# A change to a kernel

A Trainium2 kernel in raw Bass. Each change is traced through the code before it is run; then its result is given, and at the end why.

## The inputs

From the reference program:

~~~python
kernel_name = 'mk_recurrent_d1_jaxref_r8_2c53a2'
~~~

The reference program's inputs, by name, type and shape:

~~~text
L0_attn_x: float32 [1, 2048, 128]
L0_attn_Wv: float32 [128, 128]
L0_attn_Wk: float32 [128, 128]
L0_attn_Wq: float32 [128, 128]
L0_attn_Wo: float32 [128, 128]
L0_attn_bo: float32 [128]
L0_ffn_Wqkv: float32 [6, 128, 3072]
L0_ffn_q_scale: float32 [6, 64]
L0_ffn_k_scale: float32 [6, 64]
L0_ffn_Wo: float32 [6, 1024, 128]
L0_ffn_ln_g: float32 [6, 128]
L0_ffn_ln_b: float32 [6, 128]
L0_ffn_W1: float32 [6, 128, 682]
L0_ffn_b1: float32 [6, 682]
L0_ffn_W2: float32 [6, 341, 128]
L0_ffn_b2: float32 [6, 128]
~~~

## The kernel

This version passes the check below. Parts that the changes do not touch are left out, as marked.

~~~python
from contextlib import ExitStack
import numpy as np
import concourse.bass as bass
from concourse import mybir
F32 = mybir.dt.float32
F32R = mybir.dt.float32r
BF16 = mybir.dt.bfloat16
ALU = mybir.AluOpType
ACT = mybir.ActivationFunctionType
AX = mybir.AxisListType
P = 128
SEQ = 2048
DIM = 128
TILES = SEQ // P
BANK = 512
# ... lines 16 to 20 left out
RING = 3
ROUND = 4 * (4 * TILES + 2)
LEAD = 20
PSLOTS = 8
PVLAG = 2
VCOL = 32
DEPTH = 6
NH = 16
HD = 64
PAIRS = NH // 2
WIN = 32
NWIN = P // WIN
KEYS = 2 * WIN
INNER = NH * HD
FF = int(DIM * 4 * 2 / 3)
FFT = 3
FFL = FF - (FFT - 1) * P
STEPS = DEPTH * TILES
EPS = 1e-5
LAST = 5
def need(eng, sem, value):
    if not isinstance(value, int) or value > 0:
        eng.wait_ge(sem, value)
def layer_of(n):
    l = n // TILES if isinstance(n, int) else (n >> 4)
    return l if isinstance(n, int) else l.with_bounds(min_val=0, max_val=DEPTH - 1)
# ... lines 47 to 52 stand in the diff
        return persistent.enter_context(nc.sbuf_tensor(name, shape, dt))
# ... lines 54 to 60 stand in the diff
            wout = ctx.enter_context(nc.sbuf_tensor("wout", [P, DIM], F32))
# ... lines 62 to 70 stand in the diff
            return ctx.enter_context(nc.sbuf_tensor(name, shape, dt))
        def sem(name):
            return ctx.enter_context(nc.semaphore(name))
        xin = sb("xin", [P, TILES, DIM])
        xc = sb("xc", [P, TILES, DIM])
        sq = sb("sq", [P, TILES, DIM])
        mean = sb("mean", [P, TILES])
        std = sb("std", [P, TILES])
        rstd = sb("rstd", [P, TILES])
        w = sb("w_in", [P, 3, DIM])
        split = sb("split", [P, 4, SEQ], F32R)
        ps = ctx.enter_context(nc.psum_tensor("psA", [P, 8, BANK], F32))
        x_in, w_in, cst_in, stored = sem("x_in"), sem("w_in_s"), sem("cst_in"), sem("stored")
        v_sum, v_mean, v_xc, v_var, v_rstd, v_xn = (sem(f"v_{n}") for n in ("sum", "mean", "xc", "var", "rstd", "xn"))
        a_sq, p_xt, a_xt, p_qk, v_hi, v_lo, p_v, a_v = (
            sem(n) for n in ("a_sq", "p_xt", "a_xt", "p_qk", "v_hi", "v_lo", "p_v", "a_v"))
        g_zero, a_std = sem("g_zero"), sem("a_std")
        block = ctx.enter_context(nc.Block())
        @block.sync
        def _(sp):
            sp.dma_start(xin[:], x[0].rearrange("(t p) d -> p t d", p=P)).then_inc(x_in, 16)
            sp.dma_start(ident[:], eye).then_inc(cst_in, 16)
            for n, src in enumerate((wq, wk, wv)):
                sp.dma_start(w[:, n, :], src).then_inc(w_in, 16)
            sp.dma_start(wout[:], wo).then_inc(cst_in, 16)
            sp.dma_start(bout[:], bo.rearrange("(d a) -> d a", a=1)).then_inc(cst_in, 16)
            for n in range(4):
                sp.wait_ge(v_hi if n % 2 == 0 else v_lo, 4 * (n // 2 + 1))
                sp.dma_start(scratch[n], split[:, n, :].bitcast(F32)).then_inc(stored, 16)
            sp.wait_ge(stored, 64)
        @block.gpsimd
        def _(pool):
            pool.memset(X[:, 0:1], 0.0).then_inc(g_zero, 1)
# ... lines 104 to 129 left out
        def _(act):
            act.wait_ge(v_xc, 1)
            act.activation(sq[:], xc[:], ACT.Square).then_inc(a_sq, 1)
            act.wait_ge(v_rstd, 1)
            act.activation(std[:], rstd[:], ACT.Sqrt).then_inc(a_std, 1)
            for c in range(4):
                act.wait_ge(p_xt, c + 1)
                act.activation(X[:, 1 + c * BANK:1 + (c + 1) * BANK], ps[:, c, :], ACT.Copy).then_inc(a_xt, 1)
            for c in range(4):
                act.wait_ge(p_v, c + 1)
                act.activation(vtok[:, 4 * c:4 * c + 4, :], ps[:, c, :].rearrange("p (t d) -> p t d", t=4),
                               ACT.Copy).then_inc(a_v, 1)
# ... lines 142 to 178 left out
def stage_b(nc, scratch, max_scratch, ident, vtok, otok):
    WARM = 20
    TOTAL = GH * TILES
    with ExitStack() as ctx:
        def sb(name, shape, dt=F32):
            return ctx.enter_context(nc.sbuf_tensor(name, shape, dt))
        def pb(name, shape):
            return ctx.enter_context(nc.psum_tensor(name, shape, F32))
        def sem(name):
            return ctx.enter_context(nc.semaphore(name))
# ... lines 189 to 192 left out
        prob = sb("prob", [P, PSLOTS, SEQ])
        part = sb("part", [P, 2, TILES, 4])
# ... lines 195 to 207 left out
        p_exp, a_exp, p_pv, a_oacc, p_ot, v_rden = (
            sem(n) for n in ("p_exp", "a_exp", "p_pv", "a_oacc", "p_otr", "v_rdenB"))
        slots = ring_slots()
        LOADS = 9
        block = ctx.enter_context(nc.Block())
# ... lines 213 to 252 left out
        def _(pool):
            pool.memset(zero2[:].bitcast(F32), 0.0).then_inc(g_init, 1)
            pool.memset(vs[:], 0.0).then_inc(g_init, 1)
            pool.wait_ge(g_init, 2)
            pool.memset(vs[:, :, :, GD:GD + 1], 1.0).then_inc(g_init, 1)
            pool.wait_ge(g_init, 3)
            def values(h, b):
                pool.tensor_copy(vs[:, b, :, 0:GD], vtok[:, :, bass.ds(h * GD, GD)]).then_inc(g_vs, 1)
            values(0, 0)
            values(1, 1)
            with pool.Fori(1, GH // 2) as hh:
                for b in range(2):
                    pool.wait_ge(p_pv, TILES * (hh * 2 + b - 1))
                    values(hh * 2 + b, b)
# ... lines 267 to 306 left out
            def step(w, k, lead):
                if not (isinstance(w, int) and w + LEAD >= TOTAL):
                    reduce_tile(w + LEAD, k + LEAD, lead)
                if k % TILES == PVLAG and k > PVLAG:
                    finish_head(lead * 4 + (k // TILES - 1), k // TILES - 1)
                if k % TILES == MAXSTEP and k < TOTAL - TILES:
                    split_max(lead * 4 + (k // TILES + 1), k // TILES + 1)
# ... lines 314 to 317 left out
            def step(w, k, lead):
                for half in range(2):
                    act.wait_ge(p_exp, w * 2 + half + 1)
                    if k >= PSLOTS:
                        act.wait_ge(p_pv, lead * (4 * TILES) + (k - PSLOTS + 1))
                    act.activation(prob[:, k % PSLOTS, half * 2 * BANK:(half + 1) * 2 * BANK],
                                   ps_exp[:, half, :], ACT.Exp, scale=GD ** -0.5).then_inc(a_exp, 1)
                if k % TILES == 1 and k > 1:
                    save_o(lead * 4 + (k // TILES - 1), k > TILES + 1)
# ... lines 327 to 334 left out
        def _(pe):
# ... lines 336 to 386 left out
            def step(w, k, lead):
                ahead = not (isinstance(w, int) and w + LEAD >= TOTAL)
                if ahead:
                    max_scores(w + LEAD, k + LEAD, 0, lead)
                    max_scores(w + LEAD, k + LEAD, 1, lead)
                exp_scores(w, k, 0)
                exp_scores(w, k, 1)
                if ahead:
                    max_scores(w + LEAD, k + LEAD, 2, lead)
                    max_scores(w + LEAD, k + LEAD, 3, lead)
                if k >= PVLAG:
                    value_products(w, k)
                if k % TILES == PVLAG and k > PVLAG:
                    turn_o(lead * 4 + (k // TILES - 1), k // TILES - 1, lead)
                if k % TILES == MAXSTEP and k < TOTAL - TILES:
                    turn_max(lead * 4 + (k // TILES + 1), k // TILES + 1, lead)
            walk(pe, step)
# ... lines 404 to 417 stand in the diff
                last = pe.transpose(ps[:, t // 4, t % 4 * P:(t % 4 + 1) * P], otok[:, t, :], ident[:])
                if t % 4 == 3:
                    last.then_inc(p_t, 1)
            for c in range(4):
                pe.wait_ge(a_t, c + 1)
                pe.matmul(ps[:, 4 + c, :], wout[:], ot[:, c * BANK:(c + 1) * BANK],
                          start=True, stop=True).then_inc(p_w, 1)
        @block.scalar
        def _(act):
            for c in range(4):
                act.wait_ge(p_t, c + 1)
                act.activation(ot[:, c * BANK:(c + 1) * BANK], ps[:, c, :], ACT.Copy).then_inc(a_t, 1)
        @block.vector
        def _(dve):
            for c in range(4):
# ... lines 433 to 446 stand in the diff
        scales = sb("scales", [P, DEPTH, 4, HD])
        gcol = sb("gcol", [P, DEPTH])
        bcol = sb("bcol", [P, DEPTH])
        b2col = sb("b2col", [P, DEPTH])
        b1col = sb("b1col", [P, 2, FFT, DEPTH])
        rope_sb = sb("rope_sb", [P, TILES, 4, HD])
        cscale = sb("cscale", [P, 1])
        mask_f = sb("mask_f", [P, 2, KEYS])
        mask_b = sb("mask_b", [P, 2, KEYS], BF16)
        ident_b = sb("ident_b", [P, P], BF16)
        mean_w = sb("mean_w", [P, P])
# ... lines 458 to 463 stand in the diff
        rot2 = sb("rot2", [P, 2, INNER])
        rotn = sb("rotn", [P, 2, INNER])
# ... lines 466 to 479 stand in the diff
        pT = sb("pT", [P, PAIRS, P])
        on = sb("on", [P, INNER])
# ... lines 482 to 493 stand in the diff
        w_qkv, w_o, w_1, w_2, vmoved = sem("w_qkv"), sem("w_o"), sem("w_1"), sem("w_2"), sem("vmoved")
        g_memset, v_memset, v_cst = sem("g_memset"), sem("v_memset"), sem("v_cst")
# ... lines 496 to 518 stand in the diff
        def upto(value):
# ... lines 520 to 533 stand in the diff
                    sp.dma_start(wo_sb[s * HD:(s + 1) * HD], src[s]).then_inc(w_o, 16)
            def load_1(l):
                for a in range(2):
                    sp.dma_start(w1_sb[:, a, 0:FF], lw1[l, :, a * FF:(a + 1) * FF]).then_inc(w_1, 16)
            def load_2(l):
                for j in range(FFT):
                    rows = P if j < FFT - 1 else FFL
                    sp.dma_start(w2_sb[0:rows, j, :], lw2[l, j * P:j * P + rows, :]).then_inc(w_2, 16)
            def move_v(n, r, first=False):
# ... lines 543 to 549 left out
                for s in range(2):
                    half = slice(s * PAIRS * HD, (s + 1) * PAIRS * HD)
                    row = s * KEYS
                    dst = vwin[:].rearrange("p c s q d -> p c s (q d)")
                    sp.dma_start(dst[row:row + WIN, 0:1, s, :], prev[P - WIN:P, :, half]).then_inc(vmoved, 16)
                    sp.dma_start(dst[row + WIN:row + KEYS, 0:1, s, :], cur[0:WIN, :, half]).then_inc(vmoved, 16)
# ... lines 556 to 566 stand in the diff
                sp.wait_ge(p_a, l * TILES)
                load_1(l)
                move_v(l * TILES + 2, 2)
                sp.wait_ge(p_w2, l * TILES)
                load_2(l)
# ... lines 572 to 593 stand in the diff
        def _(pool):
            pool.dma_start(rope_sb[:], rope).then_inc(cst, 16)
            pool.dma_start(cscale[:], carry_scale).then_inc(cst, 16)
            pool.dma_start(mask_f[:], mask).then_inc(cst, 16)
            pool.memset(vwin[:], 0.0).then_inc(g_memset, 1)
# ... lines 599 to 601 left out
            pool.wait_ge(par, NPAR * 16)
            pool.wait_ge(v_memset, 4)
            def shift(dst, src, t, before, done, n):
                at = t * P
                pool.tensor_copy(dst[0:P // 2, :], src[0:P // 2, bass.ds(at + 1, P)])
                for s_before, value in before:
                    need(pool, s_before, value)
                pool.tensor_copy(dst[P // 2:P, :], src[P // 2:P, bass.ds(at, P)]).then_inc(done, 1)
# ... lines 610 to 622 stand in the diff
                        pool.tensor_tensor(rot[:, part], rot[:, part], rot2[:, part], ALU.add).then_inc(add, 1)
# ... lines 624 to 630 stand in the diff
                        pool.tensor_tensor(rotn[:, part].rearrange("p (h d) -> p h d", d=HD),
                                           rot[:, part].rearrange("p (h d) -> p h d", d=HD),
                                           rnorm[:, part].unsqueeze(2).broadcast_to([P, NH, HD]),
                                           ALU.mult).then_inc(mul, 1)
                if (n := on_tile(i, 3)) is not None:
# ... lines 636 to 648 stand in the diff
            dve.memset(w1_sb[:], 0.0).then_inc(v_memset, 1)
            dve.memset(w2_sb[:], 0.0).then_inc(v_memset, 1)
            dve.memset(eps[:], EPS)
            dve.memset(kT[:], 0.0).then_inc(v_memset, 1)
            dve.memset(mean_w[:], 1.0 / DIM).then_inc(v_memset, 1)
            dve.wait_ge(cst, 48)
            dve.tensor_copy(mask_b[:], mask_f[:]).then_inc(v_cst, 1)
            dve.tensor_copy(ident_b[:], ident[:]).then_inc(v_cst, 1)
            dve.wait_ge(par, NPAR * 16)
            dve.wait_ge(g_memset, 3)
            def rotate(part, ps):
# ... lines 660 to 664 left out
                for a, b in ((0, half), (half, 0)):
                    last = dve.tensor_tensor(r2[:, :, a:a + half], x3[:, :, b:b + half],
                                             tab[:, 2 * part + 1, a:a + half].unsqueeze(1)
                                             .broadcast_to([P, NH, half]), ALU.mult)
                return last
            def sum_squares(part, n, squares, s_sum):
# ... lines 671 to 688 stand in the diff
                    cols = bass.ds((n & (TILES - 1)) * P + 1, P)
                    dve.scalar_tensor_tensor(out=X[:, cols], in0=small[0][:, 0:P], scalar=b2col[:, bass.ds(l, 1)],
                                             in1=Y[:, cols], op0=ALU.add, op1=ALU.add).then_inc(v_x, 1)
                if (n := on_tile(i, 0)) is not None:
                    dve.wait_ge(a_sqk, n + 1)
                    need(dve, g_mulk, n)
                    rotate(1, big[1]).then_inc(v_k, 1)
# ... lines 696 to 702 stand in the diff
                    dve.tensor_reduce(den[:], prob[:].rearrange("p (h k) -> p h k", k=KEYS), AX.X,
# ... lines 704 to 735 stand in the diff
                    dve.wait_ge(p_pv, n + 1)
                    dve.wait_ge(v_rden, n + 1)
                    need(dve, p_ot, n)
                    dve.tensor_tensor(on[:].rearrange("p (h d) -> p h d", d=HD),
                                      big[2][:].rearrange("p (h d) -> p h d", d=HD),
                                      rden[:].unsqueeze(2).broadcast_to([P, NH, HD]), ALU.mult).then_inc(v_on, 1)
                if (n := on_tile(i, 4)) is not None:
                    l = layer_of(n)
                    dve.wait_ge(p_a, n + 1)
                    dve.wait_ge(a_gelu, n + 1)
# ... lines 746 to 755 stand in the diff
            for l in range(DEPTH):
                half = HD // 2
                for k, vec in ((0, lqs), (2, lks)):
                    row = vec[l].rearrange("(o d) -> o d", o=1)
                    act.dma_start(scales[:, l, k, :], row.broadcast_to([P, HD])).then_inc(par, 16)
# ... lines 761 to 766 left out
            for l in range(DEPTH):
                for a in range(2):
                    for j in range(FFT):
                        rows = P if j < FFT - 1 else FFL
                        src = lb1[l, a * FF + j * P:a * FF + j * P + rows].rearrange("(d o) -> d o", o=1)
# ... lines 772 to 785 stand in the diff
                    act.activation(sq[:, 0], big[0][:], ACT.Square).then_inc(a_sqq, 1)
                if (n := on_tile(i, 3)) is not None:
                    act.wait_ge(p_ot, n + 1)
                    need(act, p_wo, n)
                    copy(oT[:].rearrange("p q t -> p (q t)"), big[2][:]).then_inc(a_oT, 1)
                if (n := on_tile(i, 0)) is not None:
                    act.wait_ge(p_k, n + 1)
                    need(act, v_ssk, n)
                    act.activation(sq[:, 1], big[1][:], ACT.Square).then_inc(a_sqk, 1)
                if (n := on_tile(i, 1)) is not None:
                    act.wait_ge(p_tk, n + 1)
                    act.wait_ge(a_carry, n + 1)
                    for s in range(2):
                        rows = slice(s * HD, (s + 1) * HD)
                        last = copy(kT[rows, :, s, WIN:WIN + P], big[2][rows].rearrange("p (q t) -> p q t", t=P))
                    last.then_inc(a_kT, 1)
                if (n := on_tile(i, 2)) is not None:
                    act.wait_ge(p_pt, n + 1)
                    need(act, p_pv, n)
                    copy(pT[:].rearrange("p q t -> p (q t)"), big[0][:]).then_inc(a_pT, 1)
                if (n := on_tile(i, 0)) is not None:
                    act.wait_ge(p_v, n + 1)
                    need(act, vmoved, (n - 2) * (NVM * 16))
                    copy(vtile[:, bass.ds(n & 3, 1), :].rearrange("p o d -> p (o d)"), big[2][:]).then_inc(a_v, 1)
                if (n := on_tile(i, 1)) is not None:
# ... lines 811 to 836 stand in the diff
            pe.wait_ge(v_cst, 2)
            def turn(ps, src):
                for p in range(PAIRS):
# ... lines 840 to 870 stand in the diff
                    turn(big[2], rotn[:, 1]).then_inc(p_tk, 1)
                if (n := on_tile(i, 5)) is not None:
# ... lines 873 to 879 stand in the diff
                    pe.wait_ge(a_exp, n + 1)
# ... lines 881 to 886 stand in the diff
                if (n := on_tile(i, 1)) is not None:
                    need(pe, v_q, upto(i + 1))
                    need(pe, a_pT, i - 1)
                    turn(big[0], rotn[:, 0]).then_inc(p_tq, 1)
                if (n := on_tile(i, 3)) is not None:
                    pe.wait_ge(a_oT, n + 1)
                    pe.wait_ge(w_o, (layer_of(n) + 1) * (NO * 16))
                    need(pe, v_x, n - 1)
                    for p in range(PAIRS):
                        last = pe.matmul(small[0][:, 0:P], wo_sb[:, p, :], oT[:, p, :],
# ... lines 897 to 917 left out
                if (n := on_tile(i, 2)) is not None:
# ... lines 919 to 923 left out
                    for p in range(PAIRS):
                        for c in range(NWIN):
                            rows = slice(c * WIN, (c + 1) * WIN)
                            last = pe.matmul(big[2][rows, p * P:(p + 1) * P], pT[:, p, rows], vwin[:, c, :, p, :],
                                             start=True, stop=True, skip_group_check=True)
                    last.then_inc(p_pv, 1)
                if (n := on_tile(i, 4)) is not None:
                    pe.wait_ge(v_yn, n + 1)
                    pe.wait_ge(w_1, (layer_of(n) + 1) * (N1 * 16))
                    need(pe, v_y, upto(i - 2))
                    for ps, a, done in ((small[1], 1, p_gate), (small[0], 0, p_a)):
                        for j in range(FFT):
                            last = pe.matmul(ps[:, j * P:(j + 1) * P], w1_sb[:, a, j * P:(j + 1) * P], yn[:],
# ... lines 937 to 947 stand in the diff
        ps = ctx.enter_context(nc.psum_tensor("psE", [P, 4, BANK], F32))
        x_in, stored, a_g, v_z, p_z, v_res = (sem(n) for n in ("x_inE", "storedE", "a_g", "v_z", "p_z", "v_res"))
# ... lines 950 to 955 stand in the diff
                sp.wait_ge(v_res, c + 1)
                sp.dma_start(rows[:, 4 * c:4 * c + 4], res[:, 4 * c:4 * c + 4]).then_inc(stored, 16)
            sp.wait_ge(stored, 64)
        @block.scalar
        def _(act):
            for c in range(4):
                act.activation(g[:, c * BANK:(c + 1) * BANK], X[:, 1 + c * BANK:1 + (c + 1) * BANK],
# ... lines 963 to 969 stand in the diff
                dve.tensor_tensor(z[:, cols], att[:, cols], g[:, cols], ALU.mult).then_inc(v_z, 1)
            for c in range(4):
                dve.wait_ge(p_z, c + 1)
                dve.tensor_tensor(res[:, 4 * c:4 * c + 4], ps[:, c, :].rearrange("p (t d) -> p t d", t=4),
                                  xin[:, 4 * c:4 * c + 4], ALU.add).then_inc(v_res, 1)
        @block.tensor
        def _(pe):
            for t in range(TILES):
                if t % 4 == 0:
                    pe.wait_ge(v_z, t // 4 + 1)
                last = pe.transpose(ps[:, t // 4, t % 4 * P:(t % 4 + 1) * P], z[:, t * P:(t + 1) * P], ident[:])
                if t % 4 == 3:
                    last.then_inc(p_z, 1)
# ... lines 983 to 991 left out
    scale = base[None, :] ** power[:, None]
# ... lines 993 to 996 left out
    carry = np.tile(base ** (P / (WIN // 2)), 2).reshape(P, 1).astype(f)
# ... lines 998 to 1019 left out
~~~

## The check

Each version is built for the chip and then run in the instruction-level simulator with its race detector on. The run must end, and the outputs must be finite and agree with the reference within bounds. A version can fail by a data race, a semaphore race, a deadlock, NaN or inf, wrong values, a read of memory that it has not written, or a refusal by the build. The simulator fills memory that was never written with NaN and refuses most reads of bytes that still belong to an earlier tile. The race detector takes semaphore waits and drains, with what follows from them, as order. Queue order serves between TensorE's matmuls and transposes, except in the row-tile case below; on another engine it does not order a compute instruction's write after an earlier compute instruction's read, whatever the distance. It also counts as data races, when nothing orders them, two engines on one PSUM bank and 32-partition quadrant, reads included; two matmuls from different row tiles of one tiling mode into one bank and quadrant; and two Pool instructions in which different Q7 cores both read or both write the same 16 partitions, the cores being counted from each operand's start partition. A wait on an engine's compute instruction covers its earlier compute instructions. Most reads of SBUF or PSUM bytes last written under another tensor's name are refused, padding included.

## Change 1, to the kernel above

~~~diff
--- before.py
+++ after.py
@@ -47,6 +47,7 @@
 def build(nc, x, wv, wk, wq, wo, bo, lqkv, lqs, lks, lwo, lg, lb, lw1, lb1, lw2, lb2,
           rope, carry_scale, mask, eye, out):
     scratch = nc.dram_tensor("split_operands", [4, DIM, SEQ], F32, kind="Internal").ap()
+    att_scratch = nc.dram_tensor("attention", [P, SEQ], F32, kind="Internal").ap()
     max_scratch = nc.dram_tensor("maxima", [2, TILES, P], F32, kind="Internal").ap()
     persistent = ExitStack()
     def keep(name, shape, dt=F32):
@@ -54,7 +55,6 @@
     with persistent:
         ident = keep("ident", [P, P])
         X = keep("X", [P, 1 + SEQ])
-        att = keep("att", [P, SEQ])
         with ExitStack() as ctx:
             vtok = ctx.enter_context(nc.sbuf_tensor("vtok", [P, TILES, DIM], F32))
             otok = ctx.enter_context(nc.sbuf_tensor("otok", [P, TILES, DIM], F32))
@@ -62,9 +62,9 @@
             bout = ctx.enter_context(nc.sbuf_tensor("bout", [P, 1], F32))
             stage_a(nc, x, wq, wk, wv, wo, bo, eye, scratch, ident, X, vtok, wout, bout)
             stage_b(nc, scratch, max_scratch, ident, vtok, otok)
-            stage_c(nc, ident, otok, wout, bout, att)
+            stage_c(nc, ident, otok, wout, bout, att_scratch)
         stage_d(nc, lqkv, lqs, lks, lwo, lg, lb, lw1, lb1, lw2, lb2, rope, carry_scale, mask, ident, X)
-        stage_e(nc, x, ident, X, att, out)
+        stage_e(nc, x, ident, X, att_scratch, out)
 def stage_a(nc, x, wq, wk, wv, wo, bo, eye, scratch, ident, X, vtok, wout, bout):
     with ExitStack() as ctx:
         def sb(name, shape, dt=F32):
@@ -404,14 +404,22 @@
             for w in range(TOTAL, TOTAL + PVLAG):
                 value_products(w, w)
             turn_o(GH - 1, GH - 1, 0)
-def stage_c(nc, ident, otok, wout, bout, att):
+def stage_c(nc, ident, otok, wout, bout, att_scratch):
     with ExitStack() as ctx:
         def sem(name):
             return ctx.enter_context(nc.semaphore(name))
         ot = ctx.enter_context(nc.sbuf_tensor("ot", [P, SEQ], F32))
+        att = ctx.enter_context(nc.sbuf_tensor("att", [P, SEQ], F32))
         ps = ctx.enter_context(nc.psum_tensor("psC", [P, 8, BANK], F32))
-        p_t, a_t, p_w, v_w = sem("p_t"), sem("a_t"), sem("p_w"), sem("v_w")
+        p_t, a_t, p_w, v_w, stored = sem("p_t"), sem("a_t"), sem("p_w"), sem("v_w"), sem("storedC")
         block = ctx.enter_context(nc.Block())
+        @block.sync
+        def _(sp):
+            for c in range(4):
+                cols = slice(c * BANK, (c + 1) * BANK)
+                sp.wait_ge(v_w, c + 1)
+                sp.dma_start(att_scratch[:, cols], att[:, cols]).then_inc(stored, 16)
+            sp.wait_ge(stored, 64)
         @block.tensor
         def _(pe):
             for t in range(TILES):
@@ -433,14 +441,15 @@
                 dve.wait_ge(p_w, c + 1)
                 dve.tensor_scalar(att[:, c * BANK:(c + 1) * BANK], ps[:, 4 + c, :], bout[:, 0:1], None,
                                   ALU.add).then_inc(v_w, 1)
-            dve.wait_ge(v_w, 4)
 def stage_d(nc, lqkv, lqs, lks, lwo, lg, lb, lw1, lb1, lw2, lb2, rope, carry_scale, mask, ident, X):
     with ExitStack() as ctx:
         def sb(name, shape, dt=F32):
             return ctx.enter_context(nc.sbuf_tensor(name, shape, dt))
         def sem(name):
             return ctx.enter_context(nc.semaphore(name))
-        wqkv = sb("wqkv", [P, 2, 3 * INNER])
+        w_hi = sb("w_hi", [P, 2, 3 * INNER], F32R)
+        w_lo = sb("w_lo", [P, 2, 3 * INNER], F32R)
+        w_new = sb("w_new", [P, 4, 3, HD])
         wo_sb = sb("wo_sb", [P, PAIRS, DIM])
         w1_sb = sb("w1_sb", [P, 2, FFT * P])
         w2_sb = sb("w2_sb", [P, FFT, DIM])
@@ -458,6 +467,8 @@
         eps = sb("eps", [P, 1])
         Y = sb("Y", [P, 1 + SEQ])
         xs = sb("xs", [P, P])
+        xs_hi = sb("xs_hi", [P, P], F32R)
+        xs_lo = sb("xs_lo", [P, P], F32R)
         ys = sb("ys", [P, P])
         tab = sb("tab", [P, 4, HD])
         rot = sb("rot", [P, 2, INNER])
@@ -466,14 +477,13 @@
         sq = sb("sqD", [P, 2, INNER])
         ssum = sb("ssum", [P, 2, NH])
         clamped = sb("clamped", [P, 2, NH])
-        norm = sb("norm", [P, 2, NH])
+        lognorm = sb("lognorm", [P, 2, NH])
         rnorm = sb("rnorm", [P, 2, NH])
         qT = sb("qT", [P, PAIRS, P])
         kT = sb("kT", [P, PAIRS, 2, WIN + P])
         vtile = sb("vtile", [P, 4, INNER])
         vwin = sb("vwin", [P, NWIN, 2, PAIRS, HD])
         mx = sb("mx", [P, NH])
-        shifted = sb("shifted", [P, NH * KEYS])
         prob = sb("probD", [P, NH * KEYS])
         den = sb("den", [P, NH])
         rden = sb("rdenD", [P, NH])
@@ -482,12 +492,10 @@
         oT = sb("oT", [P, PAIRS, P])
         yc = sb("yc", [P, P])
         ysq = sb("ysq", [P, P])
-        std = sb("stdD", [P, P])
+        logvar = sb("logvar", [P, P])
         rstd = sb("rstdD", [P, P])
-        yn0 = sb("yn0", [P, P])
         yn = sb("yn", [P, P])
         gate = sb("gate", [P, FFT, P])
-        hid = sb("hid", [P, FFT, P])
         big = [ctx.enter_context(nc.psum_tensor(f"big{n}", [P, 2 * BANK], F32)) for n in range(3)]
         small = [ctx.enter_context(nc.psum_tensor(f"small{n}", [P, BANK], F32)) for n in range(2)]
         par, cst = sem("par"), sem("cst")
@@ -496,23 +504,27 @@
         (p_tq, p_tk, p_ot, p_q, p_mu, p_k, p_wo, p_v, p_var, p_pt, p_gate, p_a, p_s, p_pv, p_w2) = (
             sem(f"p_{n}") for n in ("tq", "tk", "otD", "q", "mu", "k", "wo", "vD", "var", "pt", "gate", "a", "s",
                                     "pvD", "w2"))
-        (a_carry, a_qT, a_kT, a_oT, a_sqq, a_sqk, a_v, a_norm, a_std, a_pT, a_gelu, a_exp) = (
-            sem(f"a_{n}") for n in ("carry", "qT", "kT", "oT", "sqq", "sqk", "vD", "norm", "stdD", "pT", "gelu", "expD"))
-        (v_q, v_yc, v_ysq, v_ssq, v_k, v_ssk, v_clamp, v_rk, v_y, v_rstd, v_yn0, v_yn, v_hid, v_max, v_sub,
+        (a_carry, a_qT, a_kT, a_oT, a_sqq, a_sqk, a_v, a_lnn, a_lnv, a_rnorm, a_rstd, a_pT, a_gelu, a_exp) = (
+            sem(f"a_{n}") for n in ("carry", "qT", "kT", "oT", "sqq", "sqk", "vD", "lnn", "lnv", "rnorm", "rstdD", "pT", "gelu", "expD"))
+        (v_q, v_yc, v_ysq, v_ssq, v_k, v_ssk, v_clamp, v_y, v_xhi, v_whi, v_yn0, v_yn, v_hid, v_max, v_sub,
          v_on, v_den, v_rden, v_x) = (
-            sem(f"v_{n}") for n in ("q", "yc", "ysq", "ssq", "k", "ssk", "clamp", "rk", "y", "rstdD", "yn0",
+            sem(f"v_{n}") for n in ("q", "yc", "ysq", "ssq", "k", "ssk", "clamp", "y", "xhi", "whi", "yn0",
                                     "yn", "hid", "max", "sub", "on", "den", "rdenD", "x"))
-        (g_addq, g_mulq, g_addk, g_mulk, g_xs, g_tab, g_ys) = (
-            sem(f"g_{n}") for n in ("addq", "mulq", "addk", "mulk", "xs", "tab", "ys"))
+        (g_addq, g_mulq, g_addk, g_mulk, g_xs, g_xlo, g_wlo, g_tab, g_ys) = (
+            sem(f"g_{n}") for n in ("addq", "mulq", "addk", "mulk", "xs", "xlo", "wlo", "tab", "ys"))
         block = ctx.enter_context(nc.Block())
-        NPAR, NQKV, NO, N1, N2, NVM = 15 * DEPTH, 5, 2, 2, FFT, 10
+        NPAR, NFIRST, NSHARE, NO, N1, N2, NVM = 15 * DEPTH, 5, 2, 2, 2, FFT, 10
         def pipeline(eng, step):
             for i in range(LAST):
                 step(i)
-            with eng.Fori(LAST, STEPS) as i:
-                step(i)
+            for ends in ((LAST, STEPS - TILES), (STEPS - TILES, STEPS)):
+                with eng.Fori(*ends) as i:
+                    step(i, ends[1] < STEPS)
             for i in range(STEPS, STEPS + LAST):
-                step(i)
+                step(i, False)
+        def share(w, l, t):
+            w = w[:, bass.ds(l & 1, 1), :].rearrange("f o (a t d) -> f (o a) t d", a=3, d=HD)
+            return w[:, :, bass.ds(t, 1), :].rearrange("f a o d -> f a (o d)")
         def on_tile(i, lag):
             n = i - lag
             return None if isinstance(n, int) and not 0 <= n < STEPS else n
@@ -520,14 +532,13 @@
             return min(value, STEPS) if isinstance(value, int) else value
         @block.sync
         def _(sp):
-            def load_qkv(l):
-                whole = wqkv[:, bass.ds(l & 1, 1), :].rearrange("f o d -> f (o d)")
+            def load_first():
                 for part in range(2):
-                    src = lqkv[l, :, part * INNER:(part + 1) * INNER].rearrange("f (s p d) -> f s p d", s=2, d=HD)
-                    dst = whole[:, part * INNER:(part + 1) * INNER].rearrange("f (p s d) -> f s p d", s=2, d=HD)
+                    src = lqkv[0, :, part * INNER:(part + 1) * INNER].rearrange("f (s p d) -> f s p d", s=2, d=HD)
+                    dst = rot[:, part].rearrange("f (p s d) -> f s p d", s=2, d=HD)
                     for s in range(2):
                         sp.dma_start(dst[:, s], src[:, s]).then_inc(w_qkv, 16)
-                sp.dma_start(whole[:, 2 * INNER:], lqkv[l, :, 2 * INNER:]).then_inc(w_qkv, 16)
+                sp.dma_start(rotn[:, 0], lqkv[0, :, 2 * INNER:]).then_inc(w_qkv, 16)
             def load_o(l):
                 src = lwo[l].rearrange("(s p d) n -> s d p n", s=2, d=HD)
                 for s in range(2):
@@ -556,11 +567,9 @@
                     for c in range(1, NWIN):
                         sp.dma_start(dst[row:row + KEYS, c:c + 1, s, :],
                                      cur[WIN * (c - 1):WIN * (c + 1), :, half]).then_inc(vmoved, 16)
-            def layer(l, more):
+            def layer(l):
                 for t in (-1, 0):
                     move_v(l * TILES + t, t & 3)
-                if more:
-                    load_qkv(l + 1)
                 sp.wait_ge(p_wo, l * TILES)
                 load_o(l)
                 move_v(l * TILES + 1, 1)
@@ -572,22 +581,19 @@
                 with sp.Fori(0, 3) as g:
                     for t in range(3, 7):
                         move_v(l * TILES + g * 4 + t, t & 3)
-            load_qkv(0)
+            load_first()
             load_o(0)
             sp.wait_ge(v_memset, 4)
             load_1(0)
             load_2(0)
-            sp.wait_ge(w_qkv, NQKV * 16)
-            load_qkv(1)
             move_v(0, 0, first=True)
             for t in (1, 2):
-                move_v(t, t)
+                move_v(t, t & 3)
             with sp.Fori(0, 3) as g:
                 for t in range(3, 7):
                     move_v(g * 4 + t, t & 3)
-            with sp.Fori(1, DEPTH - 1) as l:
-                layer(l, True)
-            layer(DEPTH - 1, False)
+            with sp.Fori(1, DEPTH) as l:
+                layer(l)
             move_v(STEPS - 1, 3)
             sp.wait_ge(vmoved, NVM * 16 * STEPS)
         @block.gpsimd
@@ -610,13 +616,16 @@
                 pool.wait_ge(done, n + 1)
             def prepare(n, before):
                 t, l = n & (TILES - 1), layer_of(n)
-                need(pool, p_v, n)
+                need(pool, g_xlo, n)
                 shift(xs, X, t, before, g_xs, n)
                 need(pool, v_k, n)
                 src = rope_sb[:, bass.ds(t, 1), :, :].rearrange("p o k d -> p (o k) d")
                 fac = scales[:, bass.ds(l, 1), :, :].rearrange("p o k d -> p (o k) d")
                 pool.tensor_tensor(tab[:], src, fac, ALU.mult).then_inc(g_tab, 1)
-            def step(i):
+                pool.wait_ge(v_xhi, n + 1)
+                need(pool, p_v, n)
+                pool.tensor_tensor(xs_lo[:], xs[:], xs_hi[:].bitcast(F32), ALU.subtract).then_inc(g_xlo, 1)
+            def step(i, split=True):
                 if (n := on_tile(i, 0)) is not None:
                     for part, (done, add) in enumerate(((v_q, g_addq), (v_k, g_addk))):
                         pool.wait_ge(done, n + 1)
@@ -624,7 +633,7 @@
                 if (n := on_tile(i, -1)) is not None:
                     prepare(n, [(g_addk, n)])
                 if (n := on_tile(i, 0)) is not None:
-                    pool.wait_ge(v_rk, n + 1)
+                    pool.wait_ge(a_rnorm, n + 1)
                     for part, (add, turned, mul) in enumerate(((g_addq, p_tq, g_mulq), (g_addk, p_tk, g_mulk))):
                         pool.wait_ge(add, n + 1)
                         need(pool, turned, n)
@@ -636,13 +645,25 @@
                     pool.wait_ge(v_y, n + 1)
                     need(pool, v_yc, n)
                     shift(ys, Y, n & (TILES - 1), [(g_mulk, upto(i + 1))], g_ys, n)
+                if split and (n := on_tile(i, 0)) is not None:
+                    pool.wait_ge(v_whi, TILES + n + 1)
+                    l, t = layer_of(n) + 1, n & (TILES - 1)
+                    pool.tensor_tensor(share(w_lo, l, t), w_new[:, bass.ds(n & 3, 1)].rearrange("f o a d -> f (o a) d"),
+                                       share(w_hi, l, t).bitcast(F32), ALU.subtract).then_inc(g_wlo, 1)
             prepare(0, [(g_memset, 3)])
+            pool.wait_ge(v_whi, TILES)
+            pool.tensor_tensor(w_lo[:, 0, 0:2 * INNER], rot[:].rearrange("p a d -> p (a d)"),
+                               w_hi[:, 0, 0:2 * INNER].bitcast(F32), ALU.subtract)
+            pool.tensor_tensor(w_lo[:, 0, 2 * INNER:], rotn[:, 0], w_hi[:, 0, 2 * INNER:].bitcast(F32),
+                               ALU.subtract).then_inc(g_wlo, TILES)
             for i in range(LAST):
                 step(i)
-            with pool.Fori(LAST, STEPS - 1) as i:
+            with pool.Fori(LAST, STEPS - TILES) as i:
                 step(i)
+            with pool.Fori(STEPS - TILES, STEPS - 1) as i:
+                step(i, False)
             for i in range(STEPS - 1, STEPS + LAST):
-                step(i)
+                step(i, False)
         @block.vector
         def _(dve):
             dve.memset(b1col[:], 0.0).then_inc(v_memset, 1)
@@ -671,18 +692,26 @@
                 dve.wait_ge(squares, n + 1)
                 dve.tensor_reduce(ssum[:, part], sq[:, part].rearrange("p (h d) -> p h d", d=HD), AX.X,
                                   ALU.add).then_inc(s_sum, 1)
-            def step(i):
-                if (n := on_tile(i, 4)) is not None:
-                    dve.wait_ge(p_mu, n + 1)
-                    dve.tensor_tensor(yc[:], small[1][:, 0:P], ys[:], ALU.subtract).then_inc(v_yc, 1)
-                    dve.wait_ge(v_yc, n + 1)
-                    need(dve, p_var, n)
-                    dve.tensor_tensor(ysq[:], yc[:], yc[:], ALU.mult).then_inc(v_ysq, 1)
+            def split_x(n):
+                dve.wait_ge(g_xs, n + 1)
+                need(dve, p_v, n)
+                dve.tensor_copy(xs_hi[:], xs[:]).then_inc(v_xhi, 1)
+            dve.wait_ge(w_qkv, NFIRST * 16)
+            dve.tensor_copy(w_hi[:, 0, 0:2 * INNER], rot[:].rearrange("p a d -> p (a d)"))
+            dve.tensor_copy(w_hi[:, 0, 2 * INNER:], rotn[:, 0]).then_inc(v_whi, TILES)
+            split_x(0)
+            def step(i, split=True):
                 if (n := on_tile(i, 0)) is not None:
                     dve.wait_ge(a_sqq, n + 1)
                     dve.wait_ge(g_tab, n + 1)
                     need(dve, g_mulq, n)
                     rotate(0, big[0]).then_inc(v_q, 1)
+                if (n := on_tile(i, 4)) is not None:
+                    dve.wait_ge(p_mu, n + 1)
+                    dve.tensor_tensor(yc[:], ys[:], small[1][:, 0:P], ALU.subtract).then_inc(v_yc, 1)
+                    dve.wait_ge(v_yc, n + 1)
+                    need(dve, p_var, n)
+                    dve.tensor_tensor(ysq[:], yc[:], yc[:], ALU.mult).then_inc(v_ysq, 1)
                 if (n := on_tile(i, 5)) is not None:
                     l = layer_of(n)
                     dve.wait_ge(p_w2, n + 1)
@@ -696,7 +725,7 @@
                     sum_squares(0, n, a_sqq, v_ssq)
                     sum_squares(1, n, a_sqk, v_ssk)
                     dve.wait_ge(v_ssk, n + 1)
-                    need(dve, a_norm, n)
+                    need(dve, a_lnn, n)
                     dve.tensor_scalar(clamped[:], ssum[:], 1e-24, None, ALU.max).then_inc(v_clamp, 1)
                 if (n := on_tile(i, 2)) is not None:
                     dve.wait_ge(a_exp, n + 1)
@@ -704,32 +733,32 @@
                                       ALU.add).then_inc(v_den, 1)
                     dve.wait_ge(v_den, n + 1)
                     dve.reciprocal(rden[:], den[:]).then_inc(v_rden, 1)
+                if split and (n := on_tile(i, 0)) is not None:
+                    l, t = layer_of(n) + 1, n & (TILES - 1)
+                    dve.wait_ge(w_qkv, (n + 1) * (NSHARE * 16) + NFIRST * 16)
+                    dve.tensor_copy(share(w_hi, l, t), w_new[:, bass.ds(n & 3, 1)].rearrange(
+                        "f o a d -> f (o a) d")).then_inc(v_whi, 1)
                 if (n := on_tile(i, 3)) is not None:
                     dve.wait_ge(p_wo, n + 1)
                     cols = bass.ds((n & (TILES - 1)) * P + 1, P)
                     dve.tensor_tensor(Y[:, cols], small[0][:, 0:P], X[:, cols], ALU.add).then_inc(v_y, 1)
-                if (n := on_tile(i, 0)) is not None:
-                    dve.wait_ge(a_norm, n + 1)
-                    need(dve, g_mulk, n)
-                    dve.reciprocal(rnorm[:], norm[:]).then_inc(v_rk, 1)
+                if (n := on_tile(i, -1)) is not None:
+                    split_x(n)
                 if (n := on_tile(i, 4)) is not None:
                     l = layer_of(n)
-                    dve.wait_ge(a_std, n + 1)
-                    dve.reciprocal(rstd[:], std[:]).then_inc(v_rstd, 1)
-                    dve.wait_ge(v_rstd, n + 1)
-                    dve.scalar_tensor_tensor(out=yn0[:], in0=yc[:], scalar=-1.0, in1=rstd[:], op0=ALU.mult,
-                                             op1=ALU.mult).then_inc(v_yn0, 1)
+                    dve.wait_ge(a_rstd, n + 1)
+                    dve.tensor_tensor(ysq[:], yc[:], rstd[:], ALU.mult).then_inc(v_yn0, 1)
                     dve.wait_ge(v_yn0, n + 1)
                     need(dve, p_a, n)
-                    dve.tensor_scalar(yn[:], yn0[:], gcol[:, bass.ds(l, 1)], bcol[:, bass.ds(l, 1)], ALU.mult,
+                    dve.tensor_scalar(yn[:], ysq[:], gcol[:, bass.ds(l, 1)], bcol[:, bass.ds(l, 1)], ALU.mult,
                                       ALU.add).then_inc(v_yn, 1)
                 if (n := on_tile(i, 1)) is not None:
                     s3 = big[1][:].rearrange("p (h k) -> p h k", k=KEYS)
                     dve.wait_ge(p_s, n + 1)
                     dve.tensor_reduce(mx[:], s3, AX.X, ALU.max).then_inc(v_max, 1)
                     dve.wait_ge(v_max, n + 1)
-                    need(dve, a_exp, n)
-                    dve.tensor_tensor(shifted[:].rearrange("p (h k) -> p h k", k=KEYS), s3,
+                    need(dve, p_pt, n)
+                    dve.tensor_tensor(prob[:].rearrange("p (h k) -> p h k", k=KEYS), s3,
                                       mx[:].unsqueeze(2).broadcast_to([P, NH, KEYS]), ALU.subtract)\
                        .then_inc(v_sub, 1)
                 if (n := on_tile(i, 2)) is not None:
@@ -746,10 +775,17 @@
                     need(dve, p_w2, n)
                     for j in range(FFT):
                         last = dve.scalar_tensor_tensor(
-                            out=hid[:, j, :], in0=small[0][:, j * P:(j + 1) * P],
+                            out=gate[:, j, :], in0=small[0][:, j * P:(j + 1) * P],
                             scalar=b1col[:, 0, j, bass.ds(l, 1)], in1=gate[:, j, :], op0=ALU.add, op1=ALU.mult)
                     last.then_inc(v_hid, 1)
-            pipeline(dve, step)
+            for i in range(LAST):
+                step(i)
+            with dve.Fori(LAST, STEPS - TILES) as i:
+                step(i)
+            with dve.Fori(STEPS - TILES, STEPS - 1) as i:
+                step(i, False)
+            for i in range(STEPS - 1, STEPS + LAST):
+                step(i, False)
             dve.wait_ge(v_x, STEPS)
         @block.scalar
         def _(act):
@@ -772,14 +808,22 @@
                         act.dma_start(b1col[0:rows, a, j, l:l + 1], src).then_inc(par, 16)
             act.wait_ge(par, NPAR * 16)
             act.wait_ge(cst, 48)
+            def load_share(c):
+                l, t, r = (c >> 4) + 1, c & (TILES - 1), c & 3
+                head = (t >> 1) + (t & 1) * PAIRS
+                if not isinstance(c, int):
+                    l = l.with_bounds(min_val=1, max_val=DEPTH - 1)
+                    head = head.with_bounds(min_val=0, max_val=NH - 1)
+                heads = lqkv[bass.ds(l, 1)].rearrange("o f (a h d) -> (o f) a h d", a=3, d=HD)
+                for at, parts in ((head, slice(0, 2)), (t, slice(2, 3))):
+                    dst = w_new[:, bass.ds(r, 1), parts].rearrange("f o a d -> f (o a) d")
+                    src = heads[:, parts, bass.ds(at, 1), :].rearrange("f a o d -> f a (o d)")
+                    act.dma_start(dst, src).then_inc(w_qkv, 16)
+            act.wait_ge(w_qkv, NFIRST * 16)
+            load_share(0)
             def copy(dst, src):
                 return act.activation(dst, src, ACT.Copy)
-            def step(i):
-                if (n := on_tile(i, 1)) is not None:
-                    need(act, p_s, n)
-                    need(act, a_kT, n)
-                    act.activation(kT[:, :, :, 0:WIN], kT[:, :, :, P:P + WIN], ACT.Copy,
-                                   scale=cscale[:, 0:1]).then_inc(a_carry, 1)
+            def step(i, split=True):
                 if (n := on_tile(i, 0)) is not None:
                     act.wait_ge(p_q, n + 1)
                     need(act, v_ssq, n)
@@ -811,26 +855,47 @@
                     act.wait_ge(p_tq, n + 1)
                     copy(qT[:].rearrange("p q t -> p (q t)"), big[0][:]).then_inc(a_qT, 1)
                 if (n := on_tile(i, 0)) is not None:
+                    act.preload_act_table_set("natural_log_exp_and_others")
                     act.wait_ge(v_clamp, n + 1)
-                    need(act, v_rk, n)
-                    act.activation(norm[:], clamped[:], ACT.Sqrt).then_inc(a_norm, 1)
+                    act.activation(lognorm[:], clamped[:], ACT.Ln).then_inc(a_lnn, 1)
                 if (n := on_tile(i, 4)) is not None:
                     act.wait_ge(p_var, n + 1)
-                    need(act, v_rstd, n)
-                    act.activation(std[:], small[1][:, 0:P], ACT.Sqrt, bias=eps[:, 0:1]).then_inc(a_std, 1)
+                    act.activation(logvar[:], small[1][:, 0:P], ACT.Ln, bias=eps[:, 0:1]).then_inc(a_lnv, 1)
+                if (n := on_tile(i, 0)) is not None:
+                    act.wait_ge(a_lnn, n + 1)
+                    need(act, g_mulk, n)
+                    act.activation(rnorm[:], lognorm[:], ACT.Exp, scale=-0.5).then_inc(a_rnorm, 1)
+                if (n := on_tile(i, 4)) is not None:
+                    act.wait_ge(a_lnv, n + 1)
+                    need(act, v_yn0, n)
+                    act.activation(rstd[:], logvar[:], ACT.Exp, scale=-0.5).then_inc(a_rstd, 1)
+                if (n := on_tile(i, 0)) is not None:
+                    need(act, p_s, n)
+                    need(act, a_kT, n)
+                    act.activation(kT[:, :, :, 0:WIN], kT[:, :, :, P:P + WIN], ACT.Copy,
+                                   scale=cscale[:, 0:1]).then_inc(a_carry, 1)
+                if split and (n := on_tile(i, -1)) is not None:
+                    load_share(n)
                 if (n := on_tile(i, 1)) is not None:
                     act.wait_ge(v_sub, n + 1)
-                    need(act, p_pt, n)
-                    need(act, v_den, n)
-                    act.activation(prob[:], shifted[:], ACT.Exp).then_inc(a_exp, 1)
+                    act.activation(prob[:], prob[:], ACT.Exp).then_inc(a_exp, 1)
                 if (n := on_tile(i, 4)) is not None:
                     act.wait_ge(p_gate, n + 1)
-                    need(act, v_hid, n)
+                    need(act, p_w2, n)
                     for j in range(FFT):
                         last = act.activation(gate[:, j, :], small[1][:, j * P:(j + 1) * P], ACT.Gelu,
                                               bias=b1col[:, 1, j, bass.ds(layer_of(n), 1)])
                     last.then_inc(a_gelu, 1)
-            pipeline(act, step)
+            for i in range(LAST):
+                step(i)
+            with act.Fori(LAST, STEPS - TILES - 1) as i:
+                step(i)
+            for i in (STEPS - TILES - 1,):
+                step(i, False)
+            with act.Fori(STEPS - TILES, STEPS) as i:
+                step(i, False)
+            for i in range(STEPS, STEPS + LAST):
+                step(i, False)
         @block.tensor
         def _(pe):
             pe.wait_ge(v_memset, 5)
@@ -840,31 +905,29 @@
                     last = pe.transpose(ps[:, p * P:(p + 1) * P], src[:, p * P:(p + 1) * P], ident[:])
                 return last
             def project(ps, part, l):
-                w = wqkv[:, bass.ds(l & 1, 1), :].rearrange("f o d -> f (o d)")
+                hi, lo = (w[:, bass.ds(l & 1, 1), :].rearrange("f o d -> f (o d)") for w in (w_hi, w_lo))
                 for h in range(2):
                     at = part * INNER + h * BANK
-                    last = pe.matmul(ps[:, h * BANK:(h + 1) * BANK], xs[:], w[:, at:at + BANK],
-                                     start=True, stop=True)
+                    for k, (a, b) in enumerate(((xs_hi, hi), (xs_hi, lo), (xs_lo, hi))):
+                        last = pe.matmul(ps[:, h * BANK:(h + 1) * BANK], a[:], b[:, at:at + BANK],
+                                         start=(k == 0), stop=(k == 2))
                 return last
-            def step(i):
-                if (n := on_tile(i, 0)) is not None:
-                    pe.wait_ge(g_xs, n + 1)
-                    pe.wait_ge(w_qkv, (layer_of(n) + 1) * (NQKV * 16))
+            def step(i, split=True):
+                if (n := on_tile(i, 0)) is not None:
+                    pe.wait_ge(g_xlo, n + 1)
+                    pe.wait_ge(g_wlo, (layer_of(n) + 1) * TILES)
                     need(pe, a_qT, n - 1)
                     project(big[0], 0, layer_of(n)).then_inc(p_q, 1)
                 if (n := on_tile(i, 3)) is not None:
                     pe.wait_ge(v_on, n + 1)
                     turn(big[2], on).then_inc(p_ot, 1)
+                if (n := on_tile(i, 0)) is not None:
+                    need(pe, v_sub, n - 1)
+                    project(big[1], 1, layer_of(n)).then_inc(p_k, 1)
                 if (n := on_tile(i, 4)) is not None:
                     pe.wait_ge(g_ys, n + 1)
                     need(pe, a_gelu, n)
                     pe.matmul(small[1][:, 0:P], mean_w[:], ys[:], start=True, stop=True).then_inc(p_mu, 1)
-                if (n := on_tile(i, 0)) is not None:
-                    need(pe, v_sub, n - 1)
-                    project(big[1], 1, layer_of(n)).then_inc(p_k, 1)
-                if (n := on_tile(i, 4)) is not None:
-                    pe.wait_ge(v_ysq, n + 1)
-                    pe.matmul(small[1][:, 0:P], mean_w[:], ysq[:], start=True, stop=True).then_inc(p_var, 1)
                 if (n := on_tile(i, 1)) is not None:
                     pe.wait_ge(g_mulk, n + 1)
                     need(pe, a_oT, i - 2)
@@ -873,7 +936,7 @@
                     pe.wait_ge(v_hid, n + 1)
                     pe.wait_ge(w_2, (layer_of(n) + 1) * (N2 * 16))
                     for j in range(FFT):
-                        last = pe.matmul(small[0][:, 0:P], w2_sb[:, j, :], hid[:, j, :],
+                        last = pe.matmul(small[0][:, 0:P], w2_sb[:, j, :], gate[:, j, :],
                                          start=(j == 0), stop=(j == FFT - 1))
                     last.then_inc(p_w2, 1)
                 if (n := on_tile(i, 2)) is not None:
@@ -881,6 +944,9 @@
                     pe.wait_ge(v_q, upto(i + 1))
                     need(pe, a_qT, upto(i - 1))
                     turn(big[0], prob).then_inc(p_pt, 1)
+                if (n := on_tile(i, 4)) is not None:
+                    pe.wait_ge(v_ysq, n + 1)
+                    pe.matmul(small[1][:, 0:P], mean_w[:], ysq[:], start=True, stop=True).then_inc(p_var, 1)
                 if (n := on_tile(i, 0)) is not None:
                     need(pe, a_kT, i)
                     project(big[2], 2, layer_of(n)).then_inc(p_v, 1)
@@ -937,11 +1003,12 @@
                                              start=True, stop=True)
                         last.then_inc(done, 1)
             pipeline(pe, step)
-def stage_e(nc, x, ident, X, att, out):
+def stage_e(nc, x, ident, X, att_scratch, out):
     with ExitStack() as ctx:
         def sem(name):
             return ctx.enter_context(nc.semaphore(name))
         xin = ctx.enter_context(nc.sbuf_tensor("xinE", [P, TILES, DIM], F32))
+        att = ctx.enter_context(nc.sbuf_tensor("attE", [P, SEQ], F32))
         g = ctx.enter_context(nc.sbuf_tensor("gE", [P, SEQ], F32))
         z = ctx.enter_context(nc.sbuf_tensor("zE", [P, SEQ], F32))
         res = ctx.enter_context(nc.sbuf_tensor("resE", [P, TILES, DIM], F32))
@@ -950,6 +1017,7 @@
         block = ctx.enter_context(nc.Block())
         @block.sync
         def _(sp):
+            sp.dma_start(att[:], att_scratch).then_inc(x_in, 16)
             sp.dma_start(xin[:], x[0].rearrange("(t p) d -> p t d", p=P)).then_inc(x_in, 16)
             rows = out[0].rearrange("(t p) d -> p t d", p=P)
             for c in range(4):
@@ -963,7 +1031,7 @@
                                ACT.Silu).then_inc(a_g, 1)
         @block.vector
         def _(dve):
-            dve.wait_ge(x_in, 16)
+            dve.wait_ge(x_in, 32)
             for c in range(4):
                 cols = slice(c * BANK, (c + 1) * BANK)
                 dve.wait_ge(a_g, c + 1)
~~~

### Trace

1. Hunks in order.
 - `build`: `att` leaves SBUF for the DRAM tensor `att_scratch`.
 - stage_c: local `att`, an SP store, semaphore `storedC`; DVE's final `v_w` wait goes.
 - stage_d tensors: `w_hi`/`w_lo` (F32R), ring `w_new` of 4, `xs_hi`/`xs_lo`, `lognorm`, `logvar`. `shifted`, `hid`, `yn0`, `std`, `norm` go.
 - Semaphores renamed; `pipeline` split at STEPS-TILES.
 - SP: `load_first` stages layer 0 in `rot`/`rotn`; later QKV loads leave SP.
 - Pool: `xs_lo`, the `w_lo` shares, waits on `a_rnorm`.
 - DVE: `split_x`, the `w_hi` shares, reordered steps, in-place `prob`, `gate`, `ysq`.
 - ACT: `load_share`, Ln/Exp instead of Sqrt, carry moved.
 - PE: three-term projection, `mu` and `var` moved.
 - stage_e: `attE` loaded, wait raised to 32.

2. Attention hand-over. SP waits `v_w` c+1 before storing chunk c, then `stored` 64, the total of four DMAs. stage_e has two loads on `x_in`, and DVE waits 32, their sum. Neither wait can be met by a subset.

3. Space in stage_d, bytes per partition. ident+X 8708; w_hi+w_lo 49152; w_new 3072; wo, w1, w2 8704; scales 6144; small columns 216; rope 16384; masks, ident_b, cscale 1028; mean_w, eps, Y 8712; four xs/ys tiles 2048; tab 1024; rot, rot2, rotn, sq 32768; norms 512; qT 4096; kT 10240; vtile+vwin 32768; mx, den, rden 192; prob, on, pT, oT 16384; five norm tiles 2560; gate 1536. The sum is 206248 against about 208 KiB, which leaves about 6,600. Rounding of small tensors does not consume that.

4. Start-up weights. DVE waits `w_qkv` 80 (five DMAs) and copies `rot`/`rotn` into `w_hi`; `v_whi` becomes 16. Pool waits 16 and writes `w_lo`; `g_wlo` becomes 16. Can DVE's `rotate(0)` overwrite `rot` while Pool reads it? It waits `a_sqq` 1, which needs `p_q` 1, which needs `g_wlo` 16. Ordered.

5. Share indices. For c=1: l=1, t=1, head 0+8=8, landing at column 64. The interleaved layout (p s d) puts head s*8+p at t=2p+s, so it matches. V uses head t. Last: ACT's loop ends at i=78, loading c=79: l=5, t=15, head 15. DVE splits n=0..79. PE at layer 1 waits `g_wlo` 32 = 16+16. Counts agree.

6. Reuse of `w_hi`. Step 16 writes buffer 0 for layer 2 while layer 0's last reader is V at step 15. `split_x(16)` in step 15 waits `p_v` 16 first. Closed.

7. Reuse of ring `w_new`. ACT step i writes slot (i+1)&3, last read as share i-3. ACT has waited `g_mulk` i, signalled by Pool in step i-1, after Pool's share i-2 work. The earlier readers are covered.

8. Semaphore `w_qkv`. Question: can DVE's wait for share i be met by other increments? The lines are `act.dma_start(dst, src).then_inc(w_qkv, 16)` twice per share and `dve.wait_ge(w_qkv, (n + 1) * (NSHARE * 16) + NFIRST * 16)`.
 By hand: `load_share(0)` is issued after ACT waits 80. Step 0 of DVE waits 112. ACT step 0 issues share 1 through `on_tile(i, -1)`. Before that, ACT waits `p_q`, `p_k`, `p_v` 1, `v_clamp` 1, `a_lnn` 1; the carry needs nothing at n=0. DVE issues the clamp before its share wait, so `v_clamp` 1 says nothing of share 0. Hence share 0's two DMAs and share 1's two may all be in flight while DVE waits for 112. One DMA of each share also adds 32.
 The Trainium skill's DMA page says completion is not FIFO per issuing engine and warns of exactly this: two in-flight DMAs sharing one semaphore can let a wait pass early.

9. A middle trip, i=20. DVE waits 80+32*21=752 for share 20. ACT issues share 21 after `v_clamp` 21, `p_var` 17, `g_mulk` 20, `v_yn0` 16 and `p_s` 20. The first precedes DVE's share wait in its step 20; `g_mulk` 20 and `v_yn0` 16 belong to step 19. Var of tile 16 depends on `v_ysq` 17, also before the share wait.
 Could `p_s` 20 order it? The score lines are left out; the printed PE waits ahead of it in step 20 (among them `v_q` 21, `v_x`, `v_ysq`, `a_oT`, `g_mulk`) lead only to DVE work before the share copy. The first ACT wait that does follow the copy is `v_sub` n+1 for Exp, and it stands after `load_share(n)`. So the overlap recurs each trip. Last: share 79 is issued in step 78 beside share 78's wait.

10. In-place `prob`. The subtract waits `p_pt` n, and the earlier denominator read is waited through `v_den`. Exp waits `v_sub`, and the transpose waits `a_exp`. `gate`: Gelu waits `p_w2` n, which implies `v_hid` n. Both hold.

11. `ysq` holds yc*yc and then yn0. The second write waits `a_rstd`, hence `p_var`. The next tile's first write follows DVE's wait for `p_a`, which needs `v_yn`. `yc` is now ys minus mean, so dropping -1.0 keeps the sign.

12. `lognorm` rewritten by Ln after Exp's earlier read: ACT waits `v_clamp` n+1. DVE's step had waited `g_mulq` n, which needs `a_rnorm` n. `logvar`: `v_ysq` n+1 follows DVE's wait on `a_rstd` n. Ordered.

13. Carry for tile i waits `p_s` i and `a_kT` i, so tile i-1's scores are done with columns 0:WIN. The first carry follows `p_q` 1, behind PE's `v_memset` 5.

14. Hang check. Pool's prepare(i+1) waits `v_xhi` i+2; DVE reaches `split_x(i+1)` needing `p_v` i+1 and `p_wo`. Neither needs Pool's multiplies of tile i: PE's key transpose there is tile i-1. No cycle appears in printed lines.

15. Weighing. Space, reuse and values hold on printed lines. The fault met first is the `w_qkv` wait at DVE step 0: share 1's increments are not ordered after the wait for share 0, so different increments can meet 112. It also leaves the `w_new` read unprotected, but the semaphore is the root. The left-out score waits, or a detector treating one queue's DMAs as ordered, are the remaining doubt. The forecast is a semaphore race.

Verdict before the run: it fails with a semaphore race (chance of passing: 32 in 100).

### Result

The version failed with a semaphore race.

~~~text
SemaphoreRace: Activation (I-8966) increments semaphore 147:w_qkv from 112 to 128 and is not ordered after DVE (I-8262)'s wait for it >= 112, which can be met by Activation (I-8952) (incremented it to 96), Activation (I-8953) (incremented it to 112) and also by Activation (I-8953) (incremented it to 112) and this update: on hardware the wait may pass after either.
~~~

## Trying a fix

Step 8 found this fault. DVE's 112 is share 0's target: I-8952 and I-8953 are share 0's DMAs, and I-8966, taking `w_qkv` from 112 to 128, likely belongs to share 1. ACT must wait for DVE's previous share copy before `load_share`.

~~~diff
--- before.py
+++ after.py
@@ -876,4 +876,5 @@
                                    scale=cscale[:, 0:1]).then_inc(a_carry, 1)
                 if split and (n := on_tile(i, -1)) is not None:
+                    act.wait_ge(v_whi, TILES + n)
                     load_share(n)
                 if (n := on_tile(i, 1)) is not None:
~~~

Before share i+1, ACT waits `v_whi` 17+i, signalled by DVE's copy of share i, behind its `w_qkv` wait. Step 0 waits 17; the last wait, at step 78, is 95. Ahead of that copy DVE needs only ACT work already issued, notably `a_exp` i-1 from step i-1, so no cycle shows. No memory or semaphore is added. The ring reads stay covered by `g_mulk`. A hidden second fault is the main risk. Chance of passing: 76 in 100.

The patched version passed the check.

The run confirms that the wait on `v_whi` orders share i+1's increments behind DVE's wait for share i and causes no deadlock; the patched version was not run on a chip. It cures the fault. It gives up the overlap of share i+1's load with share i's, so the loads of at most one share are in flight. A semaphore for each slot of `w_new` could keep that overlap.

## Why change 1 failed

An increment is safe if it is ordered after the wait that does not count it, or after the increments that this wait counts. Before the change, SP's `sp.wait_ge(w_qkv, NQKV * 16)` gave `load_qkv(1)` the second order.

The Trainium skill's page on DMA says that each DMA raises its semaphore in parts and that completion is not FIFO. On a chip, early parts of share 1 could fill the count over stale bytes of `w_new`.

The trace in hindsight. The forecast was right, and by the real cause. Step 8 decided it: it found that "`v_clamp` 1 says nothing of share 0" and reached the target that the message prints.

Step 9 leaned on left-out score lines for `p_s`. The message settles step 0 only, where `need(act, p_s, n)` asks nothing; the later trips were not tested without the repair. The message also settles step 15's doubt about one queue's DMAs: the detector lets I-8953 and I-8966 meet the wait without I-8952, so it does not take their increments as landing in the order of issue. The unprotected read of `w_new` that step 15 names has the same root, and the patched version does not have it.

To carry over. When a change streams DMAs through one semaphore with rising totals, check that the next DMAs are issued only after the earlier total has been reached, or after an event that follows the consumer's wait for it. A signal that the consumer gives before that wait does not serve.
